# A change to a kernel

A Trainium2 kernel in Tile for eight cores. Each change is traced through the code before it is run; then its result is given, and at the end why.

## The inputs

From the reference program:

~~~python
kernel_name = 'mk_seq_preln_d1_jaxref_r4_cf9b87'
~~~

The reference program's inputs, by name, type and shape, before any split over the cores:

~~~text
L0_attn_input_tensor: bfloat16 [4, 1024, 256]
L0_attn_ln_gamma: bfloat16 [256]
L0_attn_ln_beta: bfloat16 [256]
L0_attn_W_in: bfloat16 [256, 1160]
L0_attn_b_in: bfloat16 [1160]
L0_attn_A_log: bfloat16 [8]
L0_attn_D_skip: bfloat16 [8]
L0_attn_dt_bias: bfloat16 [8]
L0_attn_W_out: bfloat16 [512, 256]
L0_attn_b_out: bfloat16 [256]
L0_ffn_Wr: bfloat16 [8, 256]
L0_ffn_br: bfloat16 [8]
L0_ffn_Wl1: bfloat16 [8, 256, 1024]
L0_ffn_bl1: bfloat16 [8, 1024]
L0_ffn_Wl2: bfloat16 [8, 512, 256]
L0_ffn_bl2: bfloat16 [8, 256]
L0_ffn_biases_N: bfloat16 [8]
~~~

## The kernel

This version passes the check below.

~~~python
import concourse.bass as bass
from concourse import mybir
F32 = mybir.dt.float32
BF = mybir.dt.bfloat16
ACT = mybir.ActivationFunctionType
OP = mybir.AluOpType
EPS = 1e-5
NT = 4
ORDERED = {mybir.EngineType.PE, mybir.EngineType.Activation, mybir.EngineType.DVE, mybir.EngineType.Pool}
def input_shard_spec():
    return {"L0_attn_input_tensor": (("core_a", "core_b"), "hbm", None)}
def kernel(tc, ins, outs):
    nc = tc.nc
    V, S, G, PE = nc.vector, nc.scalar, nc.gpsimd, nc.tensor
    out = outs[0]
    x = ins["L0_attn_input_tensor"]
    W_in, W_out = ins["L0_attn_W_in"], ins["L0_attn_W_out"]
    Wl1, Wl2 = ins["L0_ffn_Wl1"], ins["L0_ffn_Wl2"]
    with (
        tc.sbuf_pool(name="const", bufs=1) as cp,
        tc.sbuf_pool(name="work", bufs=2) as wp,
        tc.psum_pool(name="ps", bufs=1) as pp,
    ):
        pid = nc.vector.partition_id()
        def ps_t():
            return pp.tile([128, 1024], BF, tag="pt", name="pt", bufs=2)
        def ps_m(shape=(128, 512)):
            return pp.tile(list(shape), F32, tag="mm", name="mm", bufs=6)
        x_sb = cp.tile([128, NT, 256], BF, name="x_sb")
        xv = x[:, :, :].rearrange("b (c p) d -> p (b c) d", p=128)
        nc.sync.dma_start(out=x_sb[:, 0:2, :], in_=xv[:, 0:2, :])
        nc.scalar.dma_start(out=x_sb[:, 2:4, :], in_=xv[:, 2:4, :])
        w_in = cp.tile([128, 2, 1160], BF, name="w_in")
        w_inv = W_in[:, :].rearrange("(k p) n -> p k n", p=128)
        nc.scalar.dma_start(out=w_in[:, :, 512:1160], in_=w_inv[:, :, 512:1160])
        vec = cp.tile([4, 128], BF, name="vec")
        nc.sync.dma_start(out=vec[0:2, :], in_=ins["L0_attn_ln_gamma"][:].rearrange("(k p) -> k p", p=128))
        nc.sync.dma_start(out=vec[2:4, :], in_=ins["L0_attn_ln_beta"][:].rearrange("(k p) -> k p", p=128))
        srow = cp.tile([1, 32], BF, name="srow")
        nc.sync.dma_start(out=srow[:, 0:8], in_=ins["L0_attn_A_log"][:].unsqueeze(0))
        nc.sync.dma_start(out=srow[:, 8:16], in_=ins["L0_attn_D_skip"][:].unsqueeze(0))
        ones = cp.tile([128, 512], BF, name="ones")
        V.memset(ones[:], 1.0)
        o128 = ones[:, 0:128]
        mhalf = cp.tile([128, 4], F32, name="mhalf")
        V.memset(mhalf[:], -0.5)
        one1 = cp.tile([128, 1], F32, name="one1")
        V.memset(one1[:], 0.0)
        brow = cp.tile([128, 1160], BF, name="brow")
        V.memset(brow[:], 0.0)
        nc.sync.dma_start(out=brow[0:1, :], in_=ins["L0_attn_b_in"][:].unsqueeze(0))
        nc.sync.dma_start(out=brow[1:2, 1152:1160], in_=ins["L0_attn_dt_bias"][:].unsqueeze(0))
        w_cc = cp.tile([128, 2, 128], BF, name="w_cc")
        b_cc = cp.tile([128, 128], BF, name="b_cc")
        V.memset(b_cc[:], 0.0)
        for g in range(2):
            nc.sync.dma_start(out=w_cc[:, :, g * 64 : (g + 1) * 64], in_=w_inv[:, :, 1088:1152])
            nc.sync.dma_start(out=b_cc[0:1, g * 64 : (g + 1) * 64], in_=ins["L0_attn_b_in"][1088:1152].unsqueeze(0))
        nc.sync.dma_start(out=w_in[:, :, 0:512], in_=w_inv[:, :, 0:512])
        w_out = cp.tile([128, 4, 256], BF, name="w_out")
        nc.sync.dma_start(out=w_out[:], in_=W_out[:, :].rearrange("(k p) n -> p k n", p=128))
        bl2 = cp.tile([128, 8, 256], BF, name="bl2")
        nc.sync.dma_start(out=bl2[:].rearrange("p e d -> p (e d)"),
                          in_=ins["L0_ffn_bl2"][:, :].rearrange("e d -> (e d)").partition_broadcast(128))
        wl1 = cp.tile([128, 8, 2, 1024], BF, name="wl1")
        wl2 = cp.tile([128, 8, 4, 256], BF, name="wl2")
        def load_experts(q):
            nc.sync.dma_start(
                out=wl1[:, 2 * q : 2 * q + 2, :, :],
                in_=Wl1[2 * q : 2 * q + 2, :, :].rearrange("e (k p) n -> p e k n", p=128),
            )
            nc.sync.dma_start(
                out=wl2[:, 2 * q : 2 * q + 2, :, :],
                in_=Wl2[2 * q : 2 * q + 2, :, :].rearrange("e (k p) n -> p e k n", p=128),
            )
        vec2 = cp.tile([64, 128], BF, name="vec2")
        wr = cp.tile([8, 256], BF, name="wr")
        bo = cp.tile([128, 272], BF, name="bo")
        V.memset(bo[:], 0.0)
        nc.sync.dma_start(out=bo[0:1, 0:256], in_=ins["L0_attn_b_out"][:].unsqueeze(0))
        nc.sync.dma_start(out=bo[0:1, 256:264], in_=ins["L0_ffn_br"][:].unsqueeze(0))
        nc.sync.dma_start(out=bo[0:1, 264:272], in_=ins["L0_ffn_br"][:].unsqueeze(0))
        nc.sync.dma_start(out=bo[1:2, 264:272], in_=ins["L0_ffn_biases_N"][:].unsqueeze(0))
        nc.sync.dma_start(out=wr[:], in_=ins["L0_ffn_Wr"][:, :])
        nc.sync.dma_start(out=vec2[:, :], in_=ins["L0_ffn_bl1"][:, :].rearrange("e (m p) -> (e m) p", p=128))
        load_experts(0)
        ident = cp.tile([128, 128], BF, name="ident")
        triU = cp.tile([128, 128], BF, name="triU")
        triS = cp.tile([128, 128], BF, name="triS")
        m1 = cp.tile([128, 128], BF, name="m1")
        triX = cp.tile([128, 128, 8], BF, name="triX")
        iotaX = cp.tile([128, 64, 8], BF, name="iotaX")
        flags = cp.tile([128, 2], F32, name="flags")
        V.memset(flags[:, 0:1], 0.0)
        V.memset(flags[:, 1:2], 1.0)
        st = cp.tile([128, NT, 6], F32, name="st")
        mv = cp.tile([128, NT, 2], F32, name="mv")
        rv = cp.tile([128, NT], F32, name="rv")
        u = cp.tile([128, NT, 256], BF, name="u")
        nT = cp.tile([128, 2, 512], BF, name="nT")
        vcol = cp.tile([128, 4], F32, name="vcol")
        bc = cp.tile([128, 16], F32, name="bc")
        eA = cp.tile([128, 8], F32, name="eA")
        D_bc = cp.tile([128, 8], BF, name="D_bc")
        dmy = cp.tile([128, 1], F32, name="dmy")
        dt = cp.tile([128, NT, 8], F32, name="dt")
        a = cp.tile([128, NT, 8], BF, name="a")
        ecs = cp.tile([128, 152], F32, name="ecs")
        dtw = cp.tile([128, 2, NT, 8], F32, name="dtw")
        xwF = cp.tile([128, NT, 8, 64], BF, name="xwF")
        DI = cp.tile([128, 8, 128], BF, name="DI")
        xs = cp.tile([128, NT, 8, 64], BF, name="xs")
        xw = cp.tile([128, 3, 8, 64], BF, name="xw")
        dtx = cp.tile([128, NT, 8, 64], BF, name="dtx")
        Bt = cp.tile([128, NT, 64], BF, name="Bt")
        BT = cp.tile([64, 512], BF, name="BT")
        CT = cp.tile([128, 512], BF, name="CT")
        dec = cp.tile([128, NT, 4], F32, name="dec")
        pdec = cp.tile([128, NT, 4], F32, name="pdec")
        H = cp.tile([128, 3, 256], F32, name="H")
        hp = cp.tile([128, 256], BF, name="hp")
        hb = cp.tile([128, NT, 256], BF, name="hb")
        Fb = cp.tile([128, 256], BF, name="Fb")
        aU = cp.tile([128, NT, 128, 8], BF, name="aU")
        M = cp.tile([128, NT, 8, 128], BF, name="M")
        sz = cp.tile([128, NT, 512], BF, name="sz")
        r1 = cp.tile([128, NT], F32, name="r1")
        nm1 = cp.tile([128, NT], F32, name="nm1")
        base = cp.tile([128, NT, 256], F32, name="base")
        every = cp.tile([128, 8, 256], BF, name="every")
        vcol2 = cp.tile([128, 64], F32, name="vcol2")
        wrT = cp.tile([128, 2, 16], BF, name="wrT")
        x1 = cp.tile([128, NT, 256], F32, name="x1")
        n2 = cp.tile([128, NT, 256], BF, name="n2")
        x2 = cp.tile([128, NT, 256], BF, name="x2")
        s2 = cp.tile([128, NT, 6], F32, name="s2")
        m2 = cp.tile([128, NT, 2], F32, name="m2")
        def spin(n, w=512):
            pw = ps_m()
            for _ in range(n):
                PE.matmul(pw[:, 0:w], lhsT=o128, rhs=ones[:, 0:w], start=True, stop=True)
        def tok(k, c):
            return nT[:, k, c * 128 : (c + 1) * 128]
        def proj(dst, c, lo, hi):
            PE.matmul(dst, lhsT=tok(0, c), rhs=w_in[:, 0, lo:hi], start=True, stop=False)
            PE.matmul(dst, lhsT=tok(1, c), rhs=w_in[:, 1, lo:hi], start=False, stop=False)
            PE.matmul(dst, lhsT=o128, rhs=brow[:, lo:hi], start=False, stop=True)
        def rows(t):
            return t.rearrange("p h d -> p (h d)")
        with tc.manual_schedule(engines=ORDERED):
            G.iota(iotaX[:], pattern=[[1, 64], [0, 8]], base=-256, channel_multiplier=0,
                   allow_small_or_imprecise_dtypes=True)
            G.affine_select(out=ident[:], in_=o128, compare_op=OP.is_equal, fill=0.0, base=0,
                            pattern=[[-1, 128]], channel_multiplier=1)
            G.affine_select(out=triU[:], in_=o128, compare_op=OP.is_ge, fill=0.0, base=0,
                            pattern=[[1, 128]], channel_multiplier=-1)
            G.affine_select(out=m1[:], in_=o128, compare_op=OP.is_gt, fill=0.0, base=0,
                            pattern=[[-1, 128]], channel_multiplier=1)
            S.activation(out=dmy[:], in_=one1[:], func=ACT.Exp)
            for c in range(NT):
                V.bn_stats(out=st[:, c, :], in_=x_sb[:, c, :])
                if c % 2:
                    V.bn_aggr(out=mv[:, c - 1, :], in_=st[:, c - 1, :])
                    V.bn_aggr(out=mv[:, c, :], in_=st[:, c, :])
                    hs = slice(c - 1, c + 1)
                    V.tensor_scalar(out=rv[:, hs], in0=mv[:, hs, 1], scalar1=1.0 + EPS, scalar2=EPS * EPS,
                                    op0=OP.mult, op1=OP.add)
                    G.tensor_tensor(out=rv[:, hs], in0=rv[:, hs], in1=mhalf[:, 0:2], op=OP.pow)
            spin(6)
            pb = ps_m()
            PE.matmul(pb[:, 0:16], lhsT=ones[0:1, 0:128], rhs=srow[:, 0:16], start=True, stop=True)
            pt = ps_t()
            PE.transpose(pt[:, 0:4], vec[:, :], ident[0:4, 0:4])
            V.tensor_copy(out=vcol[:], in_=pt[:, 0:4])
            V.tensor_copy(out=bc[:], in_=pb[:, 0:16])
            V.tensor_copy(out=D_bc[:], in_=pb[:, 8:16])
            V.tensor_scalar(out=r1[:], in0=mv[:, :, 1], scalar1=EPS, scalar2=None, op0=OP.add)
            S.activation(out=eA[:], in_=bc[:, 0:8], func=ACT.Exp)
            S.activation(out=dmy[:], in_=eA[:, 0:1], func=ACT.Softplus)
            G.tensor_copy(out=triX[:], in_=triU[:].unsqueeze(2).to_broadcast([128, 128, 8]))
            G.tensor_tensor(out=r1[:], in0=r1[:], in1=mhalf[:], op=OP.pow)
            G.tensor_tensor(out=DI[:], in0=ident[:].unsqueeze(1).to_broadcast([128, 8, 128]),
                            in1=D_bc[:].unsqueeze(2).to_broadcast([128, 8, 128]), op=OP.mult)
            G.affine_select(out=triS[:], in_=o128, compare_op=OP.is_gt, fill=0.0, base=0,
                            pattern=[[1, 128]], channel_multiplier=-1)
            for hf in range(2):
                pt = ps_t()
                ptv = pt[:].rearrange("p (k t) -> p k t", k=2)
                for c in (2 * hf, 2 * hf + 1):
                    V.tensor_scalar(out=u[:, c, :], in0=x_sb[:, c, :], scalar1=mv[:, c, 0:1],
                                    scalar2=rv[:, c : c + 1], op0=OP.subtract, op1=OP.mult)
                for c in range(2):
                    for k in range(2):
                        PE.transpose(ptv[:, k, c * 128 : (c + 1) * 128],
                                     u[:, 2 * hf + c, k * 128 : (k + 1) * 128], ident[:])
                V.tensor_scalar(out=nT[:, 0, hf * 256 : (hf + 1) * 256], in0=ptv[:, 0, 0:256],
                                scalar1=vcol[:, 0:1], scalar2=vcol[:, 2:3], op0=OP.mult, op1=OP.add)
                S.activation(out=nT[:, 1, hf * 256 : (hf + 1) * 256], in_=ptv[:, 1, 0:256], func=ACT.Identity,
                             scale=vcol[:, 1:2], bias=vcol[:, 3:4])
                if hf == 0:
                    spin(3)
            px = {}
            def x_proj(c):
                px[c] = ps_m()
                proj(px[c][:], c, 512, 1024)
            pdt = ps_m()
            for c in (0, 1):
                proj(pdt[:, c * 8 : c * 8 + 8], c, 1152, 1160)
            x_proj(0)
            for c in (2, 3):
                proj(pdt[:, c * 8 : c * 8 + 8], c, 1152, 1160)
            S.activation(out=dt[:].rearrange("p c h -> p (c h)"), in_=pdt[:, 0:32], func=ACT.Softplus)
            V.scalar_tensor_tensor(out=a[:], in0=dt[:], scalar=-1.0, in1=eA[:].unsqueeze(1).to_broadcast([128, NT, 8]),
                                   op0=OP.mult, op1=OP.mult)
            x_proj(1)
            pBt = ps_m()
            for c in range(2):
                proj(pBt[:, c * 64 : (c + 1) * 64], c, 1024, 1088)
            pcs = ps_m()
            av = a[:].rearrange("p c h -> p (c h)")
            PE.matmul(pcs[:, 96:128], lhsT=m1[:], rhs=av, start=True, stop=False)
            for d in (1, 2, 3):
                PE.matmul(pcs[:, 96 : 128 - 8 * d], lhsT=o128, rhs=av[:, 8 * d : 32], start=False, stop=(d == 3))
            PE.matmul(pcs[:, 0:32], lhsT=triU[:], rhs=av, start=True, stop=True)
            PE.matmul(pcs[:, 32:64], lhsT=m1[:], rhs=av, start=True, stop=True)
            PE.matmul(pcs[:, 64:96], lhsT=o128, rhs=av, start=True, stop=True)
            for d in (1, 2, 3):
                PE.matmul(pcs[:, 120 + 8 * d : 152], lhsT=o128, rhs=av[:, 0 : 32 - 8 * d], start=(d == 1),
                          stop=(d == 3))
            S.activation(out=ecs[:], in_=pcs[:, 0:152], func=ACT.Exp)
            def ec(b, c):
                return ecs[:, 32 * b + 8 * c : 32 * b + 8 * c + 8]
            def a_tri(q, c):
                q.tensor_tensor(out=aU[:, c], in0=triX[:], in1=a[:, c, :].unsqueeze(1).to_broadcast([128, 128, 8]),
                                op=OP.mult)
            a_tri(V, 0)
            a_tri(G, 3)
            for b, k in ((0, 3), (1, 1)):
                V.tensor_tensor(out=rows(dtw[:, b]), in0=rows(dt[:]), in1=ecs[:, 32 * k : 32 * k + 32], op=OP.mult)
            for c in (2, 3):
                proj(pBt[:, c * 64 : (c + 1) * 64], c, 1024, 1088)
            S.copy(out=rows(Bt[:]), in_=pBt[:, 0:256])
            for c in range(NT):
                if c >= 2:
                    x_proj(c)
                V.tensor_tensor(out=xwF[:, c], in0=px[c][:].rearrange("p (h d) -> p h d", h=8),
                                in1=dtw[:, 0, c, :].unsqueeze(2).to_broadcast([128, 8, 64]), op=OP.mult)
                S.copy(out=rows(xs[:, c]), in_=px[c][:])
                if c < 3:
                    G.tensor_tensor(out=xw[:, c], in0=xs[:, c],
                                    in1=dtw[:, 1, c, :].unsqueeze(2).to_broadcast([128, 8, 64]), op=OP.mult)
            pF = ps_m()
            def final_state(c):
                for g in range(2):
                    PE.matmul(pF[64 * g : 64 * g + 64, 0:256], lhsT=Bt[:, c, :],
                              rhs=rows(xwF[:, c, 4 * g : 4 * g + 4, :]), start=(c == 0), stop=(c == 3))
            final_state(0)
            final_state(1)
            pB = ps_m()
            for k in range(2):
                PE.matmul(pB[0:64, :], lhsT=w_in[:, k, 1024:1088], rhs=nT[:, k, :], start=(k == 0), stop=False)
            PE.matmul(pB[0:64, :], lhsT=brow[:, 1024:1088], rhs=ones[:], start=False, stop=True)
            final_state(2)
            final_state(3)
            S.copy(out=Fb[:], in_=pF[:, 0:256])
            S.copy(out=BT[:], in_=pB[0:64, :])
            V.tensor_copy(out=dec[0:64], in_=ecs[0:64, 64:96].rearrange("p (c h) -> p c h", h=8)[:, :, 0:4])
            V.tensor_copy(out=dec[64:128], in_=ecs[64:128, 64:96].rearrange("p (c h) -> p c h", h=8)[:, :, 4:8])
            a_tri(V, 1)
            for e in (2, 4, 6):
                V.tensor_copy(out=wl1[0:1, e, 0, 0:1], in_=Fb[0:1, 0:1])
                V.tensor_copy(out=wl2[0:1, e, 0, 0:1], in_=Fb[0:1, 0:1])
            for q in (1, 2, 3):
                load_experts(q)
            pC = ps_m()
            for k in range(2):
                PE.matmul(pC[:], lhsT=w_cc[:, k, :], rhs=nT[:, k, :], start=(k == 0), stop=False)
            PE.matmul(pC[:], lhsT=b_cc[:], rhs=ones[:], start=False, stop=True)
            S.copy(out=CT[:], in_=pC[:])
            with tc.collective(replica_groups=[list(range(8))], shared_outs=[every[:]], sems=1) as cc:
                (recv,) = cc.sems
                inc = cc.remote_dma_broadcast_einops(every[:], Fb[:], remote_sem=recv, repeat="R p f -> S p R f")
                for c in range(NT):
                    G.tensor_tensor(out=dtx[:, c], in0=xs[:, c],
                                    in1=dt[:, c, :].unsqueeze(2).to_broadcast([128, 8, 64]), op=OP.mult)
                for c in (1, 2, 3):
                    for g in range(2):
                        ps = slice(64 * g, 64 * g + 64)
                        G.tensor_copy(out=pdec[ps, c], in_=ecs[ps, 120 + 8 * c + 4 * g : 124 + 8 * c + 4 * g])
                cc.wait_inc(recv, inc, acquire=[every[:]])
            def decay(c):
                cs = slice(c * 128, (c + 1) * 128)
                L = wp.tile([128, 8, 128], BF, name="L")
                for g in range(2):
                    pD = ps_m()
                    PE.matmul(pD[:], lhsT=m1[:], rhs=aU[:, c, 64 * g : 64 * g + 64, :].rearrange("p t h -> p (t h)"),
                              start=True, stop=True)
                    S.activation(out=L[:, :, 64 * g : 64 * g + 64], in_=pD[:].rearrange("p (t h) -> p h t", h=8),
                                 func=ACT.Exp)
                pG = ps_m()
                PE.matmul(pG[:, 0:128], lhsT=BT[:, cs], rhs=CT[0:64, cs], start=True, stop=True)
                Gm = wp.tile([128, 128], BF, name="Gm")
                V.tensor_tensor(out=Gm[:], in0=pG[:, 0:128], in1=triU[:], op=OP.mult)
                V.tensor_tensor(out=M[:, c, :, :], in0=L[:], in1=Gm[:].unsqueeze(1).to_broadcast([128, 8, 128]),
                                op=OP.mult)
            def h4(t):
                return t.rearrange("p (h d) -> p h d", h=4)
            def state(c):
                pS = ps_m()
                for g in range(2):
                    PE.matmul(pS[64 * g : 64 * g + 64, 0:256], lhsT=Bt[:, c, :],
                              rhs=rows(xw[:, c, 4 * g : 4 * g + 4, :]), start=True, stop=True)
                if c == 0:
                    V.tensor_copy(out=H[:, 0, :], in_=pS[:, 0:256])
                else:
                    t = wp.tile([128, 4, 64], F32, name="ht", bufs=3)
                    V.tensor_tensor(out=t[:], in0=h4(H[:, c - 1, :]),
                                    in1=dec[:, c, :].unsqueeze(2).to_broadcast([128, 4, 64]), op=OP.mult)
                    V.tensor_tensor(out=H[:, c, :], in0=rows(t[:]), in1=pS[:, 0:256], op=OP.add)
            a_tri(V, 2)
            decay(0)
            state(0)
            decay(1)
            state(1)
            decay(2)
            state(2)
            decay(3)
            pt = ps_t()
            PE.transpose(pt[:, 0:64], vec2[:, :], ident[0:64, 0:64])
            for k in range(2):
                PE.transpose(pt[:, 64 + k * 8 : 72 + k * 8], wr[:, k * 128 : (k + 1) * 128], ident[0:8, 0:8])
            V.tensor_copy(out=vcol2[:], in_=pt[:, 0:64])
            V.tensor_copy(out=wrT[:].rearrange("p k (b e) -> p k b e", b=2),
                          in_=pt[:, 64:80].rearrange("p (k e) -> p k e", k=2).unsqueeze(2).to_broadcast([128, 2, 2, 8]))
            V.scalar_tensor_tensor(out=nm1[:], in0=mv[:, :, 0], scalar=-1.0, in1=r1[:], op0=OP.mult, op1=OP.mult)
            V.tensor_scalar(out=r1[:], in0=r1[:], scalar1=1.0, scalar2=None, op0=OP.add)
            for c in range(NT):
                pz = ps_m()
                proj(pz[:], c, 0, 512)
                S.activation(out=sz[:, c, :], in_=pz[:], func=ACT.Silu)
            half = nc.vector.snap(pid % 2)
            slot = nc.vector.snap(pid // 2)
            V.tensor_scalar(out=hp[:].unsqueeze(1),
                            in0=every[:].rearrange("p (b z) f -> p b z f", z=2)[:, bass.ds(slot, 1), 0, :],
                            scalar1=flags[:, bass.ds(half, 1)], scalar2=None, op0=OP.mult)
            hts = {}
            for c in (1, 2, 3):
                hts[c] = wp.tile([128, 4, 64], F32, name="ht", bufs=3)
                G.tensor_tensor(out=hts[c][:], in0=h4(hp[:]),
                                in1=pdec[:, c, :].unsqueeze(2).to_broadcast([128, 4, 64]), op=OP.mult)
            def make_hb(c):
                V.tensor_tensor(out=hb[:, c, :], in0=rows(hts[c][:]), in1=H[:, c - 1, :], op=OP.add)
            tis, py, ygs, yTs = {}, {}, {}, {}
            def inter(c):
                cs = slice(c * 128, (c + 1) * 128)
                pI = [ps_m(), ps_m()]
                tis[c] = wp.tile([128, 8, 64], BF, name="ti")
                for g in range(2):
                    ps = slice(64 * g, 64 * g + 64)
                    st_in = hb[ps, c, :] if c else hp[ps, :]
                    PE.matmul(pI[g][:, 0:256], lhsT=CT[ps, cs], rhs=st_in, start=True, stop=True)
                for g in range(2):
                    V.tensor_tensor(out=tis[c][:, 4 * g : 4 * g + 4, :], in0=h4(pI[g][:, 0:256]),
                                    in1=ec(0, c)[:, 4 * g : 4 * g + 4].unsqueeze(2).to_broadcast([128, 4, 64]),
                                    op=OP.mult)
            def y_in(c):
                py[c] = ps_m()
                for h in range(8):
                    PE.matmul(py[c][:, h * 64 : (h + 1) * 64], lhsT=DI[:, h, :], rhs=xs[:, c, h, :], start=(h == 0),
                              stop=False)
                for h in range(8):
                    PE.matmul(py[c][:, h * 64 : (h + 1) * 64], lhsT=M[:, c, h, :], rhs=dtx[:, c, h, :], start=False,
                              stop=False)
            def y_out(c):
                PE.matmul(py[c][:], lhsT=ident[:], rhs=rows(tis[c][:]), start=False, stop=True)
                ygs[c] = wp.tile([128, 512], BF, name="yg")
                V.tensor_tensor(out=ygs[c][:], in0=py[c][:], in1=sz[:, c, :], op=OP.mult)
            def t_stage(c):
                pt = ps_t()
                for k in range(4):
                    PE.transpose(pt[:, k * 128 : (k + 1) * 128], ygs[c][:, k * 128 : (k + 1) * 128], ident[:])
                yTs[c] = wp.tile([128, 4, 128], BF, name="yT")
                S.copy(out=yTs[c][:].rearrange("p k t -> p (k t)"), in_=pt[:, 0:512])
            def base_of(c):
                S.activation(out=base[:, c, :], in_=x_sb[:, c, :], func=ACT.Identity, scale=r1[:, c : c + 1],
                             bias=nm1[:, c : c + 1])
            def o_stage(c):
                po = ps_m()
                for k in range(4):
                    PE.matmul(po[:, 0:256], lhsT=yTs[c][:, k, :], rhs=w_out[:, k, :], start=(k == 0), stop=False)
                PE.matmul(po[:, 0:256], lhsT=o128, rhs=bo[:, 0:256], start=False, stop=True)
                V.tensor_tensor(out=x1[:, c, :], in0=po[:, 0:256], in1=base[:, c, :], op=OP.add)
                V.bn_stats(out=s2[:, c, :], in_=x1[:, c, :])
            R = {0: {}, 1: {}}
            def r_stats(hf):
                r = R[hf]
                for c in (2 * hf, 2 * hf + 1):
                    V.bn_aggr(out=m2[:, c, :], in_=s2[:, c, :])
                r["rs"] = wp.tile([128, 2], F32, name="rs")
                V.tensor_scalar(out=r["rs"][:], in0=m2[:, 2 * hf : 2 * hf + 2, 1], scalar1=EPS, scalar2=None, op0=OP.add)
                G.tensor_tensor(out=r["rs"][:], in0=r["rs"][:], in1=mhalf[:, 0:2], op=OP.pow)
            def r_norm(hf):
                r = R[hf]
                n2T = r["n2T"] = wp.tile([128, 2, 256], BF, name="n2T")
                pt = ps_t()
                for i in range(2):
                    c = 2 * hf + i
                    V.tensor_scalar(out=n2[:, c, :], in0=x1[:, c, :], scalar1=m2[:, c, 0:1],
                                    scalar2=r["rs"][:, i : i + 1], op0=OP.subtract, op1=OP.mult)
                    for k in range(2):
                        PE.transpose(pt[:, k * 256 + i * 128 : k * 256 + (i + 1) * 128],
                                     n2[:, c, k * 128 : (k + 1) * 128], ident[:])
                V.tensor_copy(out=n2T[:, 0, :], in_=pt[:, 0:256])
                S.copy(out=n2T[:, 1, :], in_=pt[:, 256:512])
            def r_top(hf):
                r = R[hf]
                pr = r["pr"] = ps_m()
                for i in range(2):
                    o = pr[:, i * 16 : i * 16 + 16]
                    PE.matmul(o, lhsT=o128, rhs=bo[:, 256:272], start=True, stop=False)
                    for k in range(2):
                        PE.matmul(o, lhsT=r["n2T"][:, k, i * 128 : (i + 1) * 128], rhs=wrT[:, k, :], start=False,
                                  stop=(k == 1))
                mx = wp.tile([128, 2, 8], F32, name="mx")
                mk = r["mk"] = wp.tile([128, 2, 8], BF, name="mk")
                for i in range(2):
                    V.max(out=mx[:, i, :], in_=pr[:, i * 16 + 8 : i * 16 + 16])
                V.tensor_tensor(out=mk[:], in0=pr[:, 0:32].rearrange("p (i b e) -> p i b e", i=2, b=2)[:, :, 1, :],
                                in1=mx[:, :, 1:2].to_broadcast([128, 2, 8]), op=OP.is_ge)
            def r_slots(hf):
                r = R[hf]
                pk = ps_m()
                PE.matmul(pk[:, 0:16], lhsT=triS[:], rhs=rows(r["mk"][:]), start=True, stop=True)
                pos = wp.tile([128, 2, 8], BF, name="pos")
                V.scalar_tensor_tensor(out=rows(pos[:]), in0=rows(r["mk"][:]), scalar=-256.0, in1=pk[:, 0:16],
                                       op0=OP.mult, op1=OP.add)
                P = r["P"] = wp.tile([128, 2, 64, 8], BF, name="P")
                for i in range(2):
                    V.tensor_tensor(out=P[:, i], in0=iotaX[:],
                                    in1=pos[:, i, :].unsqueeze(1).to_broadcast([128, 64, 8]), op=OP.is_equal)
            def r_gates(hf):
                r = R[hf]
                ms = wp.tile([128, 2, 8], F32, name="ms")
                sS = wp.tile([128, 2], F32, name="sS")
                th = wp.tile([128, 2, 8], F32, name="th")
                for i in range(2):
                    sc = r["pr"][:, i * 16 : i * 16 + 8]
                    V.scalar_tensor_tensor(out=ms[:, i, :], in0=sc, scalar=-0.5, in1=r["mk"][:, i, :], op0=OP.mult,
                                           op1=OP.mult, accum_out=sS[:, i : i + 1])
                    S.activation(out=th[:, i, :], in_=sc, func=ACT.Tanh, bias=sS[:, i : i + 1])
                r["ew"] = wp.tile([128, 2, 8], BF, name="ew")
                V.tensor_scalar(out=r["ew"][:], in0=th[:], scalar1=0.5, scalar2=0.5, op0=OP.mult, op1=OP.add)
            def r_gather(hf):
                r = R[hf]
                xg = r["xg"] = wp.tile([128, 8, 2, 2, 64], BF, name="xg")
                for i in range(2):
                    c = 2 * hf + i
                    for k in range(2):
                        pg = ps_m()
                        PE.matmul(pg[:], lhsT=n2[:, c, k * 128 : (k + 1) * 128], rhs=rows(r["P"][:, i]), start=True,
                                  stop=True)
                        src = pg[:].rearrange("p (c e) -> p e c", e=8)
                        if k:
                            S.copy(out=xg[:, :, k, i, :], in_=src)
                        else:
                            V.tensor_copy(out=xg[:, :, k, i, :], in_=src)
            def r_scatter(hf):
                r = R[hf]
                Pw = wp.tile([128, 2, 64, 8], BF, name="Pw")
                PT = r["PT"] = wp.tile([128, 8, 128], BF, name="PT")
                pt = ps_t()
                for i in range(2):
                    V.tensor_tensor(out=Pw[:, i], in0=r["P"][:, i],
                                    in1=r["ew"][:, i, :].unsqueeze(1).to_broadcast([128, 64, 8]), op=OP.mult)
                    for e in range(8):
                        PE.transpose(pt[64 * i : 64 * i + 64, e * 128 : (e + 1) * 128], Pw[:, i, :, e], ident[:])
                S.copy(out=PT[:].rearrange("p e t -> p (e t)"), in_=pt[:])
            def experts(hf, hooks):
                xg, PT = R[hf]["xg"], None
                acc = [ps_m(), ps_m()]
                ys = [None] * 8
                def up(e):
                    xe = xg[:, e].rearrange("p k i c -> p k (i c)")
                    pa, pb = ps_m(), ps_m()
                    for m in range(4):
                        for k in range(2):
                            PE.matmul(pa[:, m * 128 : (m + 1) * 128], lhsT=wl1[:, e, k, m * 128 : (m + 1) * 128],
                                      rhs=xe[:, k, :], start=(k == 0), stop=(k == 1))
                    for m in range(4):
                        for k in range(2):
                            PE.matmul(pb[:, m * 128 : (m + 1) * 128],
                                      lhsT=wl1[:, e, k, 512 + m * 128 : 512 + (m + 1) * 128],
                                      rhs=xe[:, k, :], start=(k == 0), stop=(k == 1))
                    hT = wp.tile([128, 4, 128], BF, name="hT")
                    for m in range(4):
                        sa = wp.tile([128, 128], BF, name="sa", bufs=4)
                        j = e * 8 + m
                        S.activation(out=sa[:], in_=pa[:, m * 128 : (m + 1) * 128], func=ACT.Silu,
                                     bias=vcol2[:, j : j + 1])
                        V.scalar_tensor_tensor(out=hT[:, m, :], in0=pb[:, m * 128 : (m + 1) * 128],
                                               scalar=vcol2[:, j + 4 : j + 5], in1=sa[:], op0=OP.add, op1=OP.mult)
                    return hT
                def down(e, hT):
                    p = ps_m()
                    for m in range(4):
                        PE.matmul(p[:, 0:256], lhsT=hT[:, m, :], rhs=wl2[:, e, m, :], start=(m == 0), stop=(m == 3))
                    ys[e] = wp.tile([128, 256], BF, name="ys", bufs=3)
                    V.tensor_tensor(out=ys[e][:], in0=p[:, 0:256], in1=bl2[:, e, :], op=OP.add)
                def scat(e):
                    for i in range(2):
                        ps = slice(64 * i, 64 * i + 64)
                        PE.matmul(acc[i][:, 0:256], lhsT=R[hf]["PT"][ps, e, :], rhs=ys[e][ps, :], start=(e == 0), stop=(e == 7))
                hTs = {}
                for step in range(8 + 2):
                    if step < 8:
                        hTs[step] = up(step)
                    if step in hooks:
                        hooks[step]()
                    if 1 <= step < 9:
                        down(step - 1, hTs.pop(step - 1))
                    if step >= 2:
                        scat(step - 2)
                for i in range(2):
                    c = 2 * hf + i
                    V.tensor_tensor(out=x2[:, c, :], in0=acc[i][:, 0:256], in1=x1[:, c, :], op=OP.add)
            ov = out[:, :, :].rearrange("b s d -> (b s) d").rearrange("(r c p) d -> p r c d", r=8, p=128)
            def send(hf):
                ga = cp.tile([128, 8, 512], BF, name=f"ga{hf}")
                with tc.collective(replica_groups=[list(range(8))], shared_outs=[ga[:]], sems=1) as cc:
                    (recv,) = cc.sems
                    inc = cc.remote_dma_broadcast_einops(
                        ga[:], x2[:, 2 * hf : 2 * hf + 2, :].rearrange("p c d -> p (c d)"), remote_sem=recv,
                        repeat="R p f -> S p R f")
                    cc.wait_inc(recv, inc, acquire=[ga[:]])
                gv = ga[:].rearrange("p r (c d) -> p r c d", c=2)
                for i in range(2):
                    q = nc.sync if i else nc.scalar
                    q.dma_start(out=ov[:, :, 2 * hf + i], in_=gv[:, :, i])
            make_hb(1)
            inter(0)
            y_in(0)
            inter(1)
            y_out(0)
            make_hb(2)
            y_in(1)
            t_stage(0)
            base_of(0)
            y_out(1)
            o_stage(0)
            t_stage(1)
            base_of(1)
            inter(2)
            o_stage(1)
            r_stats(0)
            y_in(2)
            make_hb(3)
            y_out(2)
            r_norm(0)
            t_stage(2)
            base_of(2)
            inter(3)
            y_in(3)
            r_top(0)
            y_out(3)
            r_slots(0)
            o_stage(2)
            r_gather(0)
            t_stage(3)
            base_of(3)
            r_gates(0)
            r_scatter(0)
            o_stage(3)
            r_stats(1)
            hooks = {0: lambda: r_norm(1), 1: lambda: r_top(1), 2: lambda: r_slots(1), 3: lambda: r_gates(1),
                     4: lambda: r_scatter(1), 7: lambda: r_gather(1)}
            experts(0, hooks)
            send(0)
            experts(1, {})
            send(1)
~~~

## The check

Each version is built for the chip and then run in the instruction-level simulator with its race detector on. The run must end, and the outputs must be finite and agree with the reference within bounds. A version can fail by a data race, a semaphore race, a deadlock, NaN or inf, wrong values, a read of memory that it has not written, or a refusal by the build. The simulator fills memory that was never written with NaN and refuses most reads of bytes that still belong to an earlier tile. Tile gives a tile its slot at its first write; tiles of one tag take their slots in the order in which the code first writes them, while other ready work may be reordered; a deadlock over slots is found when the kernel is built.

## Change 1, to the kernel above

~~~diff
--- before.py
+++ after.py
@@ -21,7 +21,6 @@
         tc.sbuf_pool(name="work", bufs=2) as wp,
         tc.psum_pool(name="ps", bufs=1) as pp,
     ):
-        pid = nc.vector.partition_id()
         def ps_t():
             return pp.tile([128, 1024], BF, tag="pt", name="pt", bufs=2)
         def ps_m(shape=(128, 512)):
@@ -148,6 +147,9 @@
         def rows(t):
             return t.rearrange("p h d -> p (h d)")
         with tc.manual_schedule(engines=ORDERED):
+            pid = nc.vector.partition_id()
+            half = nc.vector.snap(pid % 2)
+            slot = nc.vector.snap(pid // 2)
             G.iota(iotaX[:], pattern=[[1, 64], [0, 8]], base=-256, channel_multiplier=0,
                    allow_small_or_imprecise_dtypes=True)
             G.affine_select(out=ident[:], in_=o128, compare_op=OP.is_equal, fill=0.0, base=0,
@@ -317,44 +319,22 @@
                     V.tensor_tensor(out=t[:], in0=h4(H[:, c - 1, :]),
                                     in1=dec[:, c, :].unsqueeze(2).to_broadcast([128, 4, 64]), op=OP.mult)
                     V.tensor_tensor(out=H[:, c, :], in0=rows(t[:]), in1=pS[:, 0:256], op=OP.add)
-            a_tri(V, 2)
-            decay(0)
-            state(0)
-            decay(1)
-            state(1)
-            decay(2)
-            state(2)
-            decay(3)
-            pt = ps_t()
-            PE.transpose(pt[:, 0:64], vec2[:, :], ident[0:64, 0:64])
-            for k in range(2):
-                PE.transpose(pt[:, 64 + k * 8 : 72 + k * 8], wr[:, k * 128 : (k + 1) * 128], ident[0:8, 0:8])
-            V.tensor_copy(out=vcol2[:], in_=pt[:, 0:64])
-            V.tensor_copy(out=wrT[:].rearrange("p k (b e) -> p k b e", b=2),
-                          in_=pt[:, 64:80].rearrange("p (k e) -> p k e", k=2).unsqueeze(2).to_broadcast([128, 2, 2, 8]))
-            V.scalar_tensor_tensor(out=nm1[:], in0=mv[:, :, 0], scalar=-1.0, in1=r1[:], op0=OP.mult, op1=OP.mult)
-            V.tensor_scalar(out=r1[:], in0=r1[:], scalar1=1.0, scalar2=None, op0=OP.add)
-            for c in range(NT):
-                pz = ps_m()
-                proj(pz[:], c, 0, 512)
-                S.activation(out=sz[:, c, :], in_=pz[:], func=ACT.Silu)
-            half = nc.vector.snap(pid % 2)
-            slot = nc.vector.snap(pid // 2)
-            V.tensor_scalar(out=hp[:].unsqueeze(1),
-                            in0=every[:].rearrange("p (b z) f -> p b z f", z=2)[:, bass.ds(slot, 1), 0, :],
-                            scalar1=flags[:, bass.ds(half, 1)], scalar2=None, op0=OP.mult)
             hts = {}
-            for c in (1, 2, 3):
-                hts[c] = wp.tile([128, 4, 64], F32, name="ht", bufs=3)
-                G.tensor_tensor(out=hts[c][:], in0=h4(hp[:]),
-                                in1=pdec[:, c, :].unsqueeze(2).to_broadcast([128, 4, 64]), op=OP.mult)
+            def receive():
+                V.tensor_scalar(out=hp[:].unsqueeze(1),
+                                in0=every[:].rearrange("p (b z) f -> p b z f", z=2)[:, bass.ds(slot, 1), 0, :],
+                                scalar1=flags[:, bass.ds(half, 1)], scalar2=None, op0=OP.mult)
+                for c in (1, 2, 3):
+                    hts[c] = wp.tile([128, 4, 64], F32, name="ht", bufs=3)
+                    G.tensor_tensor(out=hts[c][:], in0=h4(hp[:]),
+                                    in1=pdec[:, c, :].unsqueeze(2).to_broadcast([128, 4, 64]), op=OP.mult)
             def make_hb(c):
                 V.tensor_tensor(out=hb[:, c, :], in0=rows(hts[c][:]), in1=H[:, c - 1, :], op=OP.add)
             tis, py, ygs, yTs = {}, {}, {}, {}
             def inter(c):
                 cs = slice(c * 128, (c + 1) * 128)
                 pI = [ps_m(), ps_m()]
-                tis[c] = wp.tile([128, 8, 64], BF, name="ti")
+                tis[c] = wp.tile([128, 8, 64], BF, name="ti", bufs=4)
                 for g in range(2):
                     ps = slice(64 * g, 64 * g + 64)
                     st_in = hb[ps, c, :] if c else hp[ps, :]
@@ -382,8 +362,12 @@
                 yTs[c] = wp.tile([128, 4, 128], BF, name="yT")
                 S.copy(out=yTs[c][:].rearrange("p k t -> p (k t)"), in_=pt[:, 0:512])
             def base_of(c):
-                S.activation(out=base[:, c, :], in_=x_sb[:, c, :], func=ACT.Identity, scale=r1[:, c : c + 1],
-                             bias=nm1[:, c : c + 1])
+                G.tensor_scalar(out=base[:, c, :], in0=x_sb[:, c, :], scalar1=r1[:, c : c + 1],
+                                scalar2=nm1[:, c : c + 1], op0=OP.mult, op1=OP.add)
+            def z_gate(c):
+                pz = ps_m()
+                proj(pz[:], c, 0, 512)
+                S.activation(out=sz[:, c, :], in_=pz[:], func=ACT.Silu)
             def o_stage(c):
                 po = ps_m()
                 for k in range(4):
@@ -475,54 +459,45 @@
                     for e in range(8):
                         PE.transpose(pt[64 * i : 64 * i + 64, e * 128 : (e + 1) * 128], Pw[:, i, :, e], ident[:])
                 S.copy(out=PT[:].rearrange("p e t -> p (e t)"), in_=pt[:])
-            def experts(hf, hooks):
-                xg, PT = R[hf]["xg"], None
-                acc = [ps_m(), ps_m()]
-                ys = [None] * 8
-                def up(e):
-                    xe = xg[:, e].rearrange("p k i c -> p k (i c)")
-                    pa, pb = ps_m(), ps_m()
-                    for m in range(4):
-                        for k in range(2):
-                            PE.matmul(pa[:, m * 128 : (m + 1) * 128], lhsT=wl1[:, e, k, m * 128 : (m + 1) * 128],
-                                      rhs=xe[:, k, :], start=(k == 0), stop=(k == 1))
-                    for m in range(4):
-                        for k in range(2):
-                            PE.matmul(pb[:, m * 128 : (m + 1) * 128],
-                                      lhsT=wl1[:, e, k, 512 + m * 128 : 512 + (m + 1) * 128],
-                                      rhs=xe[:, k, :], start=(k == 0), stop=(k == 1))
-                    hT = wp.tile([128, 4, 128], BF, name="hT")
-                    for m in range(4):
-                        sa = wp.tile([128, 128], BF, name="sa", bufs=4)
-                        j = e * 8 + m
-                        S.activation(out=sa[:], in_=pa[:, m * 128 : (m + 1) * 128], func=ACT.Silu,
-                                     bias=vcol2[:, j : j + 1])
-                        V.scalar_tensor_tensor(out=hT[:, m, :], in0=pb[:, m * 128 : (m + 1) * 128],
-                                               scalar=vcol2[:, j + 4 : j + 5], in1=sa[:], op0=OP.add, op1=OP.mult)
-                    return hT
-                def down(e, hT):
-                    p = ps_m()
-                    for m in range(4):
-                        PE.matmul(p[:, 0:256], lhsT=hT[:, m, :], rhs=wl2[:, e, m, :], start=(m == 0), stop=(m == 3))
-                    ys[e] = wp.tile([128, 256], BF, name="ys", bufs=3)
-                    V.tensor_tensor(out=ys[e][:], in0=p[:, 0:256], in1=bl2[:, e, :], op=OP.add)
-                def scat(e):
+            xs_, ys, hTs, acc = {}, {}, {}, {}
+            def up(hf, e):
+                xe = R[hf]["xg"][:, e].rearrange("p k i c -> p k (i c)")
+                pa, pb = ps_m(), ps_m()
+                for m in range(4):
+                    for k in range(2):
+                        PE.matmul(pa[:, m * 128 : (m + 1) * 128], lhsT=wl1[:, e, k, m * 128 : (m + 1) * 128],
+                                  rhs=xe[:, k, :], start=(k == 0), stop=(k == 1))
+                for m in range(4):
+                    for k in range(2):
+                        PE.matmul(pb[:, m * 128 : (m + 1) * 128],
+                                  lhsT=wl1[:, e, k, 512 + m * 128 : 512 + (m + 1) * 128],
+                                  rhs=xe[:, k, :], start=(k == 0), stop=(k == 1))
+                hT = hTs[hf, e] = wp.tile([128, 4, 128], BF, name="hT")
+                for m in range(4):
+                    sa = wp.tile([128, 128], BF, name="sa", bufs=4)
+                    j = e * 8 + m
+                    S.activation(out=sa[:], in_=pa[:, m * 128 : (m + 1) * 128], func=ACT.Silu,
+                                 bias=vcol2[:, j : j + 1])
+                    V.scalar_tensor_tensor(out=hT[:, m, :], in0=pb[:, m * 128 : (m + 1) * 128],
+                                           scalar=vcol2[:, j + 4 : j + 5], in1=sa[:], op0=OP.add, op1=OP.mult)
+            def down(hf, e):
+                p = ps_m()
+                hT = hTs.pop((hf, e))
+                for m in range(4):
+                    PE.matmul(p[:, 0:256], lhsT=hT[:, m, :], rhs=wl2[:, e, m, :], start=(m == 0), stop=(m == 3))
+                ys[hf, e] = wp.tile([128, 256], BF, name="ys", bufs=3)
+                V.tensor_tensor(out=ys[hf, e][:], in0=p[:, 0:256], in1=bl2[:, e, :], op=OP.add)
+            def scat(hf, e):
+                if e == 0:
+                    acc[hf] = [ps_m(), ps_m()]
+                for i in range(2):
+                    ps = slice(64 * i, 64 * i + 64)
+                    PE.matmul(acc[hf][i][:, 0:256], lhsT=R[hf]["PT"][ps, e, :], rhs=ys[hf, e][ps, :], start=(e == 0),
+                              stop=(e == 7))
+                if e == 7:
                     for i in range(2):
-                        ps = slice(64 * i, 64 * i + 64)
-                        PE.matmul(acc[i][:, 0:256], lhsT=R[hf]["PT"][ps, e, :], rhs=ys[e][ps, :], start=(e == 0), stop=(e == 7))
-                hTs = {}
-                for step in range(8 + 2):
-                    if step < 8:
-                        hTs[step] = up(step)
-                    if step in hooks:
-                        hooks[step]()
-                    if 1 <= step < 9:
-                        down(step - 1, hTs.pop(step - 1))
-                    if step >= 2:
-                        scat(step - 2)
-                for i in range(2):
-                    c = 2 * hf + i
-                    V.tensor_tensor(out=x2[:, c, :], in0=acc[i][:, 0:256], in1=x1[:, c, :], op=OP.add)
+                        c = 2 * hf + i
+                        V.tensor_tensor(out=x2[:, c, :], in0=acc[hf][i][:, 0:256], in1=x1[:, c, :], op=OP.add)
             ov = out[:, :, :].rearrange("b s d -> (b s) d").rearrange("(r c p) d -> p r c d", r=8, p=128)
             def send(hf):
                 ga = cp.tile([128, 8, 512], BF, name=f"ga{hf}")
@@ -536,44 +511,72 @@
                 for i in range(2):
                     q = nc.sync if i else nc.scalar
                     q.dma_start(out=ov[:, :, 2 * hf + i], in_=gv[:, :, i])
+            a_tri(V, 2)
+            decay(0)
+            state(0)
+            decay(1)
+            receive()
+            inter(0)
+            state(1)
+            decay(2)
             make_hb(1)
-            inter(0)
+            inter(1)
+            state(2)
+            decay(3)
+            make_hb(2)
+            inter(2)
+            make_hb(3)
+            inter(3)
+            pt = ps_t()
+            PE.transpose(pt[:, 0:64], vec2[:, :], ident[0:64, 0:64])
+            for k in range(2):
+                PE.transpose(pt[:, 64 + k * 8 : 72 + k * 8], wr[:, k * 128 : (k + 1) * 128], ident[0:8, 0:8])
+            V.tensor_copy(out=vcol2[:], in_=pt[:, 0:64])
+            V.tensor_copy(out=wrT[:].rearrange("p k (b e) -> p k b e", b=2),
+                          in_=pt[:, 64:80].rearrange("p (k e) -> p k e", k=2).unsqueeze(2).to_broadcast([128, 2, 2, 8]))
+            V.scalar_tensor_tensor(out=nm1[:], in0=mv[:, :, 0], scalar=-1.0, in1=r1[:], op0=OP.mult, op1=OP.mult)
+            V.tensor_scalar(out=r1[:], in0=r1[:], scalar1=1.0, scalar2=None, op0=OP.add)
+            z_gate(0)
+            z_gate(1)
+            for c in range(NT):
+                base_of(c)
             y_in(0)
-            inter(1)
+            z_gate(2)
+            y_in(1)
+            z_gate(3)
             y_out(0)
-            make_hb(2)
-            y_in(1)
             t_stage(0)
-            base_of(0)
             y_out(1)
             o_stage(0)
+            y_in(2)
             t_stage(1)
-            base_of(1)
-            inter(2)
+            y_out(2)
             o_stage(1)
             r_stats(0)
-            y_in(2)
-            make_hb(3)
-            y_out(2)
+            y_in(3)
+            t_stage(2)
+            y_out(3)
             r_norm(0)
-            t_stage(2)
-            base_of(2)
-            inter(3)
-            y_in(3)
+            o_stage(2)
+            t_stage(3)
             r_top(0)
-            y_out(3)
+            o_stage(3)
             r_slots(0)
-            o_stage(2)
+            r_stats(1)
             r_gather(0)
-            t_stage(3)
-            base_of(3)
             r_gates(0)
-            r_scatter(0)
-            o_stage(3)
-            r_stats(1)
-            hooks = {0: lambda: r_norm(1), 1: lambda: r_top(1), 2: lambda: r_slots(1), 3: lambda: r_gates(1),
-                     4: lambda: r_scatter(1), 7: lambda: r_gather(1)}
-            experts(0, hooks)
-            send(0)
-            experts(1, {})
+            hooks = {0: lambda: r_scatter(0), 2: lambda: r_norm(1), 3: lambda: r_top(1), 4: lambda: r_slots(1),
+                     5: lambda: r_gather(1), 6: lambda: (r_gates(1), r_scatter(1))}
+            steps = [(hf, e) for hf in range(2) for e in range(8)]
+            for n in range(18):
+                if n < 16:
+                    up(*steps[n])
+                if n in hooks:
+                    hooks[n]()
+                if 1 <= n < 17:
+                    down(*steps[n - 1])
+                if n >= 2:
+                    scat(*steps[n - 2])
+                if n == 9:
+                    send(0)
             send(1)
~~~

### Trace

1. The hunks, in order.
 - a. `pid` moves into the manual schedule, with `half` and `slot` snapped at its start: vector-engine registers.
 - b. The straight-line block `a_tri(V, 2)` … `hp` is removed. The `hp` write and the three `hts` tiles (pool `wp`, `name="ht"`, `bufs=3`) become `receive()`.
 - c. `tis` goes from 2 to 4 buffers.
 - d. `base_of` moves from ScalarE to GpSimd; the `pz`/`sz` loop becomes `z_gate(c)`.
 - e. `experts` is split into `up`, `down` and `scat`; `acc` (tag `mm`, 6 banks) is now taken at `scat(hf, 0)`.
 - f. The final order is rewritten: `receive()` and `inter(0)` come before `state(1)`; one 18-trip loop drives both halves; `send(0)` is at n = 9.

2. Hunk a. `bass.ds(slot, 1)` and `bass.ds(half, 1)` are used by `V.tensor_scalar`, on the engine that snapped them. `pid // 2` is 0..3 over an axis of 4, and `pid % 2` is 0..1 over the two columns of `flags`. Both columns are memset before the schedule. Taking values by `snap` early does not change them. This closes.

3. Hunk b, data. `receive()` reads `every`, acquired by `cc.wait_inc(recv, inc, acquire=[every[:]])`, which stands earlier in the code. The `hts` writes read `pdec[:, c]` for c = 1, 2, 3, written for both partition halves inside that collective block on GpSimd. `hp` is written whole, [128, 256]. The bytes are all written before being read.

4. Hunk b, slots. Which tiles share tag `ht`? In `state`: `t = wp.tile([128, 4, 64], F32, name="ht", bufs=3)`, for c = 1 and 2 only. In `receive`: `hts[c] = wp.tile([128, 4, 64], F32, name="ht", bufs=3)`, three times. Pool, name, shape and count agree, so they are one tag with 3 slots.
 In the earlier version the first writes ran t(1), t(2), hts[1], hts[2], hts[3]. Each t was released by the `H` add directly after it, so hts[1] took the last slot and the other two took the released slots.
 In the new version the order is `state(0)` (no `t`, as c == 0 copies), `decay(1)`, `receive()`, `inter(0)`, `state(1)`, `decay(2)`, `make_hb(1)`, `inter(1)`, `state(2)`. The first writes run hts[1], hts[2], hts[3], t(1), t(2).

5. Can t(1) get a slot? After `receive()` all 3 slots are held. hts[1] is read only by `make_hb(1)`, hts[2] only by `make_hb(2)`, and hts[3] only by `make_hb(3)`. Each is a VectorE instruction:
 `V.tensor_tensor(out=hb[:, c, :], in0=rows(hts[c][:]), in1=H[:, c - 1, :], op=OP.add)`.
 t(1) is first written by VectorE in `state(1)`: `V.tensor_tensor(out=t[:], in0=h4(H[:, c - 1, :]), ...)`. That instruction comes before `make_hb(1)` in the code.

6. Could the scheduler run `make_hb(1)` first? Its inputs, hts[1] and H[:, 0], are ready by then, so the data would allow it. But `tc.manual_schedule(engines=ORDERED)` lists `EngineType.DVE`, so the VectorE instructions keep code order. Thus t(1) waits for the release of hts[1], that release waits for `make_hb(1)`, and `make_hb(1)` stands behind t(1) on VectorE. The cycle closes on one engine and holds on every core.

7. Could t(1) be written before the hts tiles? One tag's tiles are first written in code order, and hts[1..3] precede t(1). So t(1) cannot overtake them.

8. Hunk c. The `ti` tiles for c = 0..3 are all written by `inter` before the first `y_out(0)` reads one. Four live tiles need 4 slots, and 4 are given. The growth is two tiles of 8·64·2 = 1024 bytes per partition, 2 KiB in all, which is small. Each `inter` takes two `mm` banks, released by its own two VectorE multiplies. This closes.

9. Hunk d. `G.tensor_scalar` reads SBUF `x_sb` in BF16 with two [128, 1] F32 operands and writes SBUF `base` in F32. No PSUM operand is involved, which the Trainium skill's PSUM page would forbid for GpSimd. `r1` and `nm1` are written on VectorE just before the `base_of` loop, with `nm1` taken from `r1` before the +1. `z_gate(c)` comes before `y_out(c)` for every c: z_gate 0 and 1, then 2 and 3, then `y_out(0)`. The values agree with the old affine.

10. Hunk e, banks. At n = 2 the live `mm` tiles are acc[0] (2) plus the pa, pb and p of the running steps. From n = 3 `pr` adds one until `r_gates(1)` at n = 6. At n = 4, `up` takes two, `pk` one, and acc and pr hold three: 6 in all. The VectorE and ScalarE reads of pa and pb come before the hook's, so banks free in order. At n = 9, `scat(0, 7)` reads out acc[0] into `x2`; at n = 10, `scat(1, 0)` takes acc[1]. No cycle shows here.

11. Hunk e, order. `r_scatter(0)` at n = 0 writes PT before `scat(0, 0)` at n = 2. `r_gather(1)` at n = 5 and `r_scatter(1)` at n = 6 come before `up(1, 0)` at n = 8 and `scat(1, 0)` at n = 10. `ys` has 3 slots and at most two are live. `send(0)` at n = 9 follows the `x2` writes for c = 0 and 1 in the same trip. This closes.

12. Weighing. The `ht` cycle of steps 4 to 7 needs no particular timing: three slots, three holders whose only readers stand later on the ordered VectorE, and a fourth tile asked for first. The build finds a deadlock over slots, so this is met before any simulated value. No operand checked would be refused earlier. The forecast is a deadlock, reported when the kernel is built, at the `ht` tile of `state(1)`.

Verdict before the run: it deadlocks (chance of passing: 3 in 100).

### Result

The version deadlocked.

~~~text
concourse.bass_interp.DeadlockException: Deadlock detected!
Tile ht_433 (needed by I-434, InstTensorTensor from kernel.py::319) is waiting for a slot of tag 'ht' (without tag= or offset=, a tile's tag is its name) of pool 'work' (bufs=3); all of that tag's slots are held by ht_417, ht_419, ht_421.
If the tiles on a line above must be live at the same time, raise bufs= for their tag or give some of them another tag.
Core 0, ins I-435, InstTensorTensor from kernel.py::321 deadlocked waiting for instruction I-434, InstTensorTensor from kernel.py::319 to complete in instruction I-435
Core 0, ins I-446, InstTensorTensor from kernel.py::305 deadlocked waiting for instruction I-435, InstTensorTensor from kernel.py::321 to start in instruction I-446
Core 0, ins I-447, InstTensorTensor from kernel.py::306 deadlocked waiting for instruction I-446, InstTensorTensor from kernel.py::305 to complete in instruction I-447
Core 0, ins I-448, InstTensorTensor from kernel.py::332 deadlocked waiting for instruction I-447, InstTensorTensor from kernel.py::306 to start in instruction I-448
Core 0, ins I-452, InstMatmult from kernel.py::341 deadlocked waiting for instruction I-448, InstTensorTensor from kernel.py::332 to complete in instruction I-452
Core 0, ins I-453, InstMatmult from kernel.py::341 deadlocked waiting for instruction I-448, InstTensorTensor from kernel.py::332 to complete in instruction I-453
Core 0, ins I-453, InstMatmult from kernel.py::341 deadlocked waiting for instruction I-452, InstMatmult from kernel.py::341 to start in instruction I-453
Core 0, ins I-454, InstTensorTensor from kernel.py::343 deadlocked waiting for instruction I-452, InstMatmult from kernel.py::341 to complete in instruction I-454
Core 0, ins I-454, InstTensorTensor from kernel.py::343 deadlocked waiting for instruction I-448, InstTensorTensor from kernel.py::332 to start in instruction I-454
Core 0, ins I-455, InstTensorTensor from kernel.py::343 deadlocked waiting 
~~~

## Trying a fix

Steps 4 to 7 found it: ht_433, first written by I-434 at line 319, is t(1), and ht_417, ht_419 and ht_421 are hts[1..3]. The repair can give `t` a slot that does not depend on `make_hb`; a separate tag keeps the new order.

~~~diff
--- before.py
+++ after.py
@@ -316,5 +316,5 @@
                     V.tensor_copy(out=H[:, 0, :], in_=pS[:, 0:256])
                 else:
-                    t = wp.tile([128, 4, 64], F32, name="ht", bufs=3)
+                    t = wp.tile([128, 4, 64], F32, name="hdec", bufs=1)
                     V.tensor_tensor(out=t[:], in0=h4(H[:, c - 1, :]),
                                     in1=dec[:, c, :].unsqueeze(2).to_broadcast([128, 4, 64]), op=OP.mult)
~~~

The three `hts` tiles now own all three `ht` slots, and t(1) and t(2) share one `hdec` slot; the `H` add behind t(1) frees it before t(2). The cost is 1 KiB per partition, against roughly 202 KB already counted and about 208 KiB usable. The `mm`, `pt`, `ti`, `hT` and `ys` tiles show no second cycle. What remains is a fault that the deadlock hid, such as the Pool form of `base_of` or the interleaved halves. Chance of passing: 87 in 100.

The patched version passed the check.

The pass confirms that the separate `hdec` tag removes the slot cycle and that no second fault stops the check. It does not prove each hunk alone, and the patched version was not run on a chip. The patch cures the fault and keeps the new order. Its single slot gives up no overlap, since t(2) reads the `H[:, 1]` that t(1)'s `H` add writes. Raising `bufs=` for the shared tag to 4, as the message offers, would by the same count free `t(1)` too, but that was not run.

## Why change 1 failed

The deciding rule comes from the statement of the check and the code: a slot is taken at first write, tiles of one tag are first written in code order, and engines listed in `ORDERED` keep program order.

Before the change, `state(1)` and `state(2)` stood ahead of the hts writes, and each `t` could be released by the `H` add right after it.

On a chip. The build stops while the instructions are being ordered, so no program exists and nothing reaches a chip.

The trace in hindsight. The forecast was right, and by the real cause. Steps 5 to 7 decided it.

Step 10 is loose in its counts, though no bank cycle hides there. "From n = 3 `pr` adds one until `r_gates(1)` at n = 6" is true: `r_top(1)` takes `pr` at n = 3, and `r_norm(1)` takes only a `pt` tile. But "acc[0] (2) plus the pa, pb and p of the running steps" at n = 2 holds only late in that trip: `acc[hf] = [ps_m(), ps_m()]` is reached in `scat(0, 0)`, after `up` and `down` of that trip, so acc is not yet taken when they take their banks. The "6 in all" at n = 4 leaves out the `p` of `down(0, 3)`, a seventh request, which may have to wait for a bank; the reads that free pa, pb and `pk` stand before it in the code, so no cycle follows. Step 4's account of which slot each tile took in the earlier version is not settled by the code, which shows only that both `t` tiles could be released.

The pass of the patched version settles the open doubts about banks, `ti` slots and `base_of` on GpSimd as far as the check goes.

To carry over. When a reordering moves long-lived tiles ahead of short-lived tiles of the same tag, count the tag's live tiles at each first write, and see whether the release of every slot's holder waits for the waiting write, through the order of an engine or through data.
